# A change to a kernel

A Trainium2 kernel in Tile for eight cores. Each change is traced through the code before it is run; then its result is given, and at the end why.

## The inputs

From the reference program:

~~~python
kernel_name = 'mk_seq_postln_d1_jaxref_r8_26aad3'
_drawn_inputs = setup_float32
def setup_float32(seed: int=0):
    np.random.seed(seed)
    _w = jnp.asarray
    def _L0_attn_setup():
        import jax, jax.numpy as jnp
        import numpy as np
        import math
        NUM_HEADS = 8
        D_HEAD = 128
        DEPTH = 1
        LAMBDA_INIT = 0.8 - 0.6 * math.exp(-0.3 * DEPTH)
        EPS = 1e-05
        key = jax.random.key(0)
        ks = jax.random.split(key, 10)
        B, N, D = (2, 256, 128)
        s = 0.02
        return {'X': jax.random.normal(ks[0], (B, N, D), jnp.float32), 'Wq': jax.random.normal(ks[1], (2 * D_HEAD * NUM_HEADS, D), jnp.float32) * s, 'Wk': jax.random.normal(ks[2], (2 * D_HEAD * NUM_HEADS, D), jnp.float32) * s, 'Wv': jax.random.normal(ks[3], (2 * D_HEAD * NUM_HEADS, D), jnp.float32) * s, 'Wo': jax.random.normal(ks[4], (D, 2 * D_HEAD * NUM_HEADS), jnp.float32) * s, 'lambda_q1': jax.random.normal(ks[5], (NUM_HEADS, D_HEAD), jnp.float32) * 0.1, 'lambda_k1': jax.random.normal(ks[6], (NUM_HEADS, D_HEAD), jnp.float32) * 0.1, 'lambda_q2': jax.random.normal(ks[7], (NUM_HEADS, D_HEAD), jnp.float32) * 0.1, 'lambda_k2': jax.random.normal(ks[8], (NUM_HEADS, D_HEAD), jnp.float32) * 0.1, 'rms_scale': jnp.ones((2 * D_HEAD,), jnp.float32)}
    _L0_attn_in = _L0_attn_setup()
    def _L0_ffn_setup():
        import jax, jax.numpy as jnp
        import numpy as np
        NUM_EXPERTS = 8
        EXPERT_CAPACITY = 2.0
        key = jax.random.key(0)
        k1, k2, k3, k4 = jax.random.split(key, 4)
        B, T, C, H, E = (4, 512, 128, 512, NUM_EXPERTS)
        x = jax.random.normal(k1, (B, T, C), jnp.float32)
        gate_w = jax.random.normal(k2, (C, E), jnp.float32) * 0.02
        w1 = jax.random.normal(k3, (E, C, H), jnp.float32) * 0.02
        w2 = jax.random.normal(k4, (E, H, C), jnp.float32) * 0.02
        return {'x': x, 'gate_w': gate_w, 'w1': w1, 'w2': w2}
    _L0_ffn_in = _L0_ffn_setup()
    _d = {'L0_attn_X': _L0_attn_in['X'], 'L0_attn_Wq': _L0_attn_in['Wq'], 'L0_attn_Wk': _L0_attn_in['Wk'], 'L0_attn_Wv': _L0_attn_in['Wv'], 'L0_attn_Wo': _L0_attn_in['Wo'], 'L0_attn_lambda_q1': _L0_attn_in['lambda_q1'], 'L0_attn_lambda_k1': _L0_attn_in['lambda_k1'], 'L0_attn_lambda_q2': _L0_attn_in['lambda_q2'], 'L0_attn_lambda_k2': _L0_attn_in['lambda_k2'], 'L0_attn_rms_scale': _L0_attn_in['rms_scale'], 'L0_ffn_gate_w': _L0_ffn_in['gate_w'], 'L0_ffn_w1': _L0_ffn_in['w1'], 'L0_ffn_w2': _L0_ffn_in['w2']}
    _x0 = _d['L0_attn_X']
    _d['L0_attn_X'] = jax.random.normal(jax.random.fold_in(jax.random.key(0), 1), (2, 1024, 128), dtype=_x0.dtype)
    del _x0
    return _d
def setup_float32(seed=0):
    import zlib
    import numpy as np
    out = dict(_drawn_inputs(seed))
    spreads = {'L0_attn_rms_scale': (1.0, 0.2)}
    factors = {'L0_attn_lambda_k2': 3.025, 'L0_ffn_gate_w': 5.373, 'L0_ffn_w1': 4.805, 'L0_ffn_w2': 4.739}
    for name, (base, spread) in spreads.items():
        noise = np.random.default_rng([zlib.crc32(name.encode()), seed]).standard_normal(out[name].shape)
        drawn = base * np.exp(spread * noise) if base else spread * noise
        out[name] = jnp.asarray(drawn.astype(out[name].dtype))
    for name, factor in factors.items():
        out[name] = (out[name] * factor).astype(out[name].dtype)
    return out
def setup_inputs():
    return {k: jnp.asarray(v).astype(jnp.bfloat16) for k, v in setup_float32(0).items()}
~~~

## The kernel

This version passes the check below.

~~~python
import math
import concourse.bass as bass
from concourse import mybir
from concourse.masks import make_identity
F32 = mybir.dt.float32
F16 = mybir.dt.float16
BF = mybir.dt.bfloat16
ALU = mybir.AluOpType
ACTF = mybir.ActivationFunctionType
ENG = mybir.EngineType
LAMBDA_INIT = 0.8 - 0.6 * math.exp(-0.3)
SCALE = 1.0 / math.sqrt(128.0)
EPS = 1e-5
GROUP = [list(range(8))]
ROUNDS = 4
CAND = 32
WAYS = CAND + 1
def input_shard_spec():
    return {"L0_attn_X": ("core_a", None, None)}
def kernel(tc, ins, outs):
    nc = tc.nc
    with tc.manual_schedule(engines={ENG.PE, ENG.Activation, ENG.DVE, ENG.Pool, ENG.SP}):
        kernel_body(tc, nc, ins, outs)
def kernel_body(tc, nc, ins, outs):
    X = ins["L0_attn_X"]
    out = outs[0]
    with tc.sbuf_pool(name="cst", bufs=1) as cst, tc.sbuf_pool(name="work", bufs=3) as work:
        wqo = cst.tile([128, 2, 128], BF, name="wqo")
        wko = cst.tile([128, 2, 128], BF, name="wko")
        wvo = cst.tile([128, 2, 128], BF, name="wvo")
        woo = cst.tile([128, 128, 2], BF, name="woo")
        wq0 = cst.tile([128, 2, 128], BF, name="wq0")
        wk0 = cst.tile([128, 2, 128], BF, name="wk0")
        xk = cst.tile([128, 8, 128], BF, name="xk")
        w1 = cst.tile([128, 8, 512], BF, name="w1")
        w2 = cst.tile([128, 8, 4, 128], BF, name="w2")
        gw = cst.tile([128, 8], BF, name="gw")
        gs = cst.tile([128, 2], BF, name="gs")
        lam4 = cst.tile([8, 4, 128], BF, name="lam4")
        Wq, Wk, Wv, Wo = (ins["L0_attn_W" + c] for c in "qkvo")
        pairs = "(p j) d -> p j d"
        warm = cst.tile([128, 256], BF, name="warm")
        idb = cst.tile([128, 128], BF, name="idb")
        nc.sync.dma_start(out=wq0[:], in_=Wq[0:256, :].rearrange(pairs, j=2))
        nc.scalar.dma_start(out=wk0[:], in_=Wk[0:256, :].rearrange(pairs, j=2))
        nc.sync.dma_start(out=xk[:], in_=X[0].rearrange("(p t) d -> p t d", t=8))
        nc.vector.memset(warm[:], 0.0)
        make_identity(nc, idb[:])
        nc.scalar.preload_act_table_set("natural_log_exp_and_others")
        pid_sp = nc.sync.partition_id()
        pid_act = nc.scalar.partition_id()
        hrow = bass.ds(pid_sp * 256, 256)
        hrow_act = bass.ds(pid_act * 256, 256)
        nc.sync.dma_start(out=wqo[:], in_=Wq[hrow, :].rearrange(pairs, j=2))
        nc.sync.dma_start(out=wko[:], in_=Wk[hrow, :].rearrange(pairs, j=2))
        nc.scalar.dma_start(out=woo[:], in_=Wo[:, hrow_act].rearrange("d (p j) -> d p j", j=2))
        nc.scalar.dma_start(out=wvo[:], in_=Wv[hrow_act, :].rearrange(pairs, j=2))
        nc.gpsimd.dma_start(out=gw[:], in_=ins["L0_ffn_gate_w"][:, :])
        nc.gpsimd.dma_start(out=gs[:], in_=ins["L0_attn_rms_scale"].rearrange("(p j) -> p j", j=2))
        for i, n in enumerate(("lambda_q1", "lambda_k1", "lambda_q2", "lambda_k2")):
            nc.sync.dma_start(out=lam4[:, i], in_=ins["L0_attn_" + n][:, :])
        idf = cst.tile([128, 128], F32, name="idf")
        idh = cst.tile([128, 136], F16, name="idh")
        onesf = cst.tile([128, 128], F32, name="onesf")
        onesb = cst.tile([128, 128], BF, name="onesb")
        onesh = cst.tile([128, 128], F16, name="onesh")
        mhalf = cst.tile([128, 2], F32, name="mhalf")
        epst = cst.tile([128, 1], F32, name="epst")
        xk1 = cst.tile([128, 8, 130], BF, name="xk1")
        nc.vector.memset(onesb[:], 1.0)
        nc.vector.memset(onesf[:], 1.0)
        nc.vector.memset(onesh[:], 1.0)
        nc.vector.memset(mhalf[:], -0.5)
        nc.vector.memset(epst[:], EPS)
        nc.vector.memset(xk1[:, :, 128:130], 1.0)
        ci = cst.tile([128, CAND], mybir.dt.int32, name="ci")
        cio = cst.tile([128, ROUNDS, CAND], F32, name="cio")
        nc.vector.tensor_copy(idf[:], idb[:])
        nc.vector.tensor_copy(idh[:, 0:128], idb[:])
        nc.gpsimd.tensor_copy(xk1[:, 0:4, 0:128], xk[:, 0:4])
        nc.gpsimd.tensor_copy(xk1[:, 4:8, 0:128], xk[:, 4:8])
        nc.gpsimd.iota(ci[:], [[1, CAND]], base=1, channel_multiplier=0)
        for r in range(ROUNDS):
            nc.gpsimd.tensor_scalar(cio[:, r], ci[:], float(WAYS) ** -(r + 1), None, op0=ALU.mult)
        xoT = cst.tile([128, 256], BF, name="xoT")
        xT = cst.tile([128, 8, 128], BF, name="xT")
        M0 = cst.tile([128, 256], F16, name="M0")
        ownM = cst.tile([128, 256], F16, name="ownM")
        ownG = cst.tile([128, 264], F16, name="ownG")
        allM = cst.tile([128, 8, 256], F16, name="allM")
        allG = cst.tile([128, 8, 264], F16, name="allG")
        QT = cst.tile([128, 8, 512], F16, name="QT")
        nlam = cst.tile([128, 8], F32, name="nlam")
        acc = cst.tile([128, 2, 136], F32, name="acc")
        gsf = cst.tile([128, 2], F32, name="gsf")
        gwc = cst.tile([128, 8], F32, name="gwc")
        gwl = cst.tile([128, 8], F16, name="gwl")
        woT = cst.tile([128, 2, 136], F16, name="woT")
        pid = nc.vector.partition_id()
        own_t = bass.ds((pid % 4) * 2, 2)
        x1 = cst.tile([128, 2, 128], F32, name="x1")
        x1b = cst.tile([128, 2, 128], BF, name="x1b")
        x1T = cst.tile([128, 256], BF, name="x1T")
        p = cst.tile([128, 2, 8], F32, name="p")
        pall = cst.tile([128, 8, 16], F32, name="pall")
        pown = cst.tile([128, 8, 2], F32, name="pown")
        tall = cst.tile([128, 8, 2], F32, name="tall")
        wm = cst.tile([128, 2, 8], F32, name="wm")
        z = cst.tile([128, 2, 128], F32, name="z")
        fin = cst.tile([128, 2, 128], BF, name="fin")
        allo = cst.tile([128, 8, 256], BF, name="allo")
        with tc.psum_pool(name="pS", bufs=3) as pS, tc.psum_pool(name="pU", bufs=3) as pU, tc.psum_pool(
            name="pM", bufs=1
        ) as pM:
            def misc(shape, dt, tag="mA", name="misc"):
                return pM.tile(shape, dt, tag=tag, name=name)
            def heat(n):
                t = pU.tile([128, 256], F32, tag="U", name="heat")
                for _ in range(n):
                    nc.tensor.matmul(t[:], lhsT=warm[:, 0:128], rhs=warm[:], start=True, stop=True)
            def maps(dst, wq, wk):
                ts = [misc([128, 128], F32, tag=tag, name="pmap") for tag in ("mA", "mB")]
                for j in range(2):
                    for m in range(2):
                        nc.tensor.matmul(
                            ts[m][:], lhsT=wq[m * 64 : m * 64 + 64, j], rhs=wk[m * 64 : m * 64 + 64, j],
                            start=(j == 0), stop=(j == 1),
                        )
                nc.scalar.copy(dst[:, 0:128], ts[0][:])
                nc.vector.tensor_copy(dst[:, 128:256], ts[1][:])
            def own_maps():
                maps(ownM, wqo, wko)
            def own_gate():
                nc.vector.tensor_copy(gsf[:], gs[:])
                t = misc([128, 8], F32, tag="mB", name="pgm")
                nc.tensor.matmul(t[:], lhsT=onesb[:], rhs=gw[:], start=True, stop=True)
                nc.vector.scalar_tensor_tensor(
                    out=gwc[:], in0=t[:], scalar=-1.0 / 128, in1=gw[:], op0=ALU.mult, op1=ALU.add
                )
                nc.vector.tensor_copy(idh[:, 128:136], gwc[:])
            def own_wo():
                t = misc([128, 2, 136], F32, tag="mA", name="pwo")
                for j in range(2):
                    nc.tensor.matmul(t[:, j], lhsT=woo[:, :, j], rhs=idh[:], start=True, stop=True)
                for j in range(2):
                    nc.vector.tensor_scalar(
                        woT[:, j], t[:, j], gsf[:, j : j + 1], 1.0 - LAMBDA_INIT, op0=ALU.mult, op1=ALU.mult
                    )
            def own_gn():
                t = misc([128, 264], F32, tag="mB", name="pgn")
                for j in range(2):
                    nc.tensor.matmul(t[:, 0:128], lhsT=wvo[:, j], rhs=wvo[:, j], start=(j == 0), stop=(j == 1))
                for j in range(2):
                    nc.tensor.matmul(t[:, 128:264], lhsT=wvo[:, j], rhs=woT[:, j], start=(j == 0), stop=(j == 1))
                nc.vector.tensor_copy(ownG[:], t[:])
            pid_pe = nc.tensor.partition_id()
            heat(5)
            maps(M0, wq0, wk0)
            heat(2)
            own_gate()
            tq = pS.tile([128, 2, 128], BF, tag="S", name="pxo")
            for j in range(2):
                nc.tensor.transpose(
                    tq[:, j], xk[:, bass.ds((pid_pe % 4) * 2 + j, 1), :].rearrange("p o d -> p (o d)"), idb[:]
                )
            nc.vector.tensor_copy(xoT[:], tq[:].rearrange("p j q -> p (j q)"))
            def emit_q(h, src):
                if h == 0:
                    for m, eng in ((0, nc.scalar.copy), (1, nc.vector.tensor_copy)):
                        t = misc([128, 256], F32, tag="mA" if m == 0 else "mB", name="pq0")
                        nc.tensor.matmul(
                            t[:], lhsT=src[:, m * 128 : m * 128 + 128], rhs=xoT[:], start=True, stop=True
                        )
                        eng(QT[:, h, m * 256 : m * 256 + 256], t[:])
                    return
                t = pS.tile([128, 512], F32, tag="S", name="pq")
                for m in range(2):
                    nc.tensor.matmul(
                        t[:, m * 256 : m * 256 + 256], lhsT=src[:, m * 128 : m * 128 + 128], rhs=xoT[:],
                        start=True, stop=True,
                    )
                nc.vector.tensor_copy(QT[:, h], t[:])
            tk = [pS.tile([128, 4, 128], BF, tag="S", name="pxk") for _ in range(2)]
            for k in range(4):
                nc.tensor.transpose(tk[0][:, k], xk[:, k], idb[:])
            nc.scalar.copy(xT[:, 0:2], tk[0][:, 0:2])
            emit_q(0, M0)
            nc.scalar.copy(xT[:, 2:4], tk[0][:, 2:4])
            own_maps()
            for k in range(4):
                nc.tensor.transpose(tk[1][:, k], xk[:, 4 + k], idb[:])
            nc.vector.tensor_copy(xT[:, 4:8], tk[1][:])
            ls = cst.tile([8, 2], F32, name="ls")
            le = cst.tile([8, 2], F32, name="le")
            def lam_a():
                pr = work.tile([8, 128], F32, name="pr")
                for i in range(2):
                    nc.vector.tensor_tensor_reduce(
                        out=pr[:], in0=lam4[:, 2 * i], in1=lam4[:, 2 * i + 1], scale=1.0, scalar=0.0,
                        op0=ALU.mult, op1=ALU.add, accum_out=ls[:, i : i + 1],
                    )
                nc.scalar.activation(le[:], ls[:], ACTF.Exp)
                nc.vector.tensor_tensor(gwl[:], gwc[:], idh[:, 128:136], op=ALU.subtract)
            def lam_b():
                nl8 = cst.tile([8, 1], F32, name="nl8")
                nc.vector.scalar_tensor_tensor(
                    out=nl8[:], in0=le[:, 1:2], scalar=-LAMBDA_INIT, in1=le[:, 0:1], op0=ALU.add, op1=ALU.subtract
                )
                dl = cst.tile([8, 8], F32, name="dl")
                nc.vector.tensor_scalar(dl[:], idf[0:8, 0:8], nl8[:], None, op0=ALU.mult)
                t = misc([128, 3, 8], F32, name="plam")
                nc.tensor.matmul(t[:, 0], lhsT=onesf[0:8, :], rhs=dl[:], start=True, stop=True)
                for j in range(2):
                    for k, g in enumerate((idh[:, 128:136], gwl[:])):
                        nc.tensor.matmul(
                            t[:, 1 + j], lhsT=xoT[:, j * 128 : j * 128 + 128], rhs=g, start=(k == 0), stop=(k == 1),
                        )
                nc.vector.tensor_copy(nlam[:], t[:, 0])
                nc.vector.tensor_copy(acc[:, :, 128:136], t[:, 1:3])
                nc.vector.tensor_copy(acc[:, :, 0:128], xk[:, own_t])
            U = {}
            E = {}
            PP = {}
            def qk(i):
                h, kt = divmod(i, 8)
                s = pS.tile([128, 512], F32, tag="S", name="S")
                if h < 7:
                    nc.tensor.matmul(s[:], lhsT=xT[:, kt], rhs=QT[:, h], start=True, stop=True)
                else:
                    j, u = divmod(kt, 4)
                    qv = QT[:, h].rearrange("p (m j q) -> p m j q", m=2, j=2)[:, :, j]
                    for k in range(2):
                        nc.tensor.matmul(
                            s[:, k * 256 : k * 256 + 256].rearrange("p (m q) -> p m q", m=2),
                            lhsT=xT[:, 2 * u + k], rhs=qv, start=True, stop=True,
                        )
                e = work.tile([128, 4, 128], F16, tag="E", bufs=8, name="E")
                nc.scalar.activation(e[:].rearrange("p a q -> p (a q)"), s[:], ACTF.Exp, scale=SCALE)
                E[i] = e
            def pv(i):
                h, kt = divmod(i, 8)
                if kt == 0:
                    U[h] = [pU.tile([128, 2, 129], F32, tag="U", name="U") for _ in range(2)]
                e = E.pop(i)
                if h < 7:
                    todo = [(j, m, kt, m * 2 + j) for j in range(2) for m in range(2)]
                else:
                    j, u = divmod(kt, 4)
                    todo = [(j, m, 2 * u + k, k * 2 + m) for k in range(2) for m in range(2)]
                for j, m, k, a in todo:
                    nc.tensor.matmul(
                        U[h][j][:, m], lhsT=e[:, a], rhs=xk1[:, k, 0:129],
                        start=(k == 0 and m == 0), stop=(k == 7 and m == 1), skip_group_check=True,
                    )
            def us_copy(h):
                us = work.tile([128, 2, 2, 129], F32, tag="us", name="us")
                for j in range(2):
                    nc.vector.tensor_copy(us[:, j], U[h][j][:])
                PP[h] = [us]
            def norm(h, us, js, P):
                rs = {}
                t1 = {}
                for j in js:
                    rs[j] = work.tile([128, 2], F32, tag="rs%d" % j, name="rs")
                    nc.vector.reciprocal(rs[j][:], us[j][:, :, 128])
                for j in js:
                    t1[j] = work.tile([128, 128], F32, tag="t1%d" % j, name="t1")
                    nc.vector.tensor_scalar(
                        t1[j][:], us[j][:, 1, 0:128], rs[j][:, 1:2], nlam[:, h : h + 1], op0=ALU.mult, op1=ALU.mult
                    )
                for j in js:
                    nc.vector.scalar_tensor_tensor(
                        out=P[:, j], in0=us[j][:, 0, 0:128], scalar=rs[j][:, 0:1], in1=t1[j][:],
                        op0=ALU.mult, op1=ALU.add,
                    )
            def post_norm(h):
                P = work.tile([128, 2, 128], F16, tag="P", name="P")
                norm(h, [PP[h][0][:, j] if h < 6 else U[h][j][:] for j in range(2)], (0, 1), P)
                PP[h] = [P]
            def post_t(h):
                P = PP[h][0]
                tp = misc([128, 2, 128], F16, tag="mA", name="tp")
                for j in range(2):
                    nc.tensor.transpose(tp[:, j], P[:, j], idh[:, 0:128])
                PT = work.tile([128, 2, 128], F16, tag="PT", name="PT")
                nc.scalar.copy(PT[:], tp[:])
                PP[h].append(PT)
            def post_gn(h):
                P, PT = PP[h]
                ss = work.tile([128, 2], F32, tag="ss", name="ss")
                gns = []
                for j in range(2):
                    gn = misc([128, 264], F32, tag="mA" if j == 0 else "mB", name="gn")
                    nc.tensor.matmul(gn[:], lhsT=PT[:, j], rhs=allG[:, h], start=True, stop=True)
                    gns.append(gn)
                for j in range(2):
                    junk = work.tile([128, 128], F32, tag="junk", name="junk")
                    nc.vector.tensor_tensor_reduce(
                        out=junk[:], in0=gns[j][:, 0:128], in1=P[:, j], scale=1.0 / 256, scalar=EPS,
                        op0=ALU.mult, op1=ALU.add, accum_out=ss[:, j : j + 1],
                    )
                r = work.tile([128, 2], F32, tag="r", name="r")
                nc.gpsimd.tensor_tensor(r[:], ss[:], mhalf[:], op=ALU.pow)
                PP[h] = [gns, r]
            def post_acc(h):
                gns, r = PP[h]
                for j in range(2):
                    nc.vector.scalar_tensor_tensor(
                        out=acc[:, j], in0=gns[j][:, 128:264], scalar=r[:, j : j + 1], in1=acc[:, j],
                        op0=ALU.mult, op1=ALU.add,
                    )
            P7 = work.tile([128, 2, 128], F16, tag="P", name="P")
            PT7 = work.tile([128, 2, 128], F16, tag="PT", name="PT")
            ss7 = work.tile([128, 2], F32, tag="ss", name="ss")
            r7 = work.tile([128, 2], F32, tag="r", name="r")
            st = work.tile([128, 2, 6], F32, tag="st", name="st")
            mv = work.tile([128, 2, 2], F32, tag="mv", name="mv")
            rstd = work.tile([128, 2], F32, name="rstd1")
            gn7 = {}
            def last_norm(j):
                norm(7, [U[7][k][:] for k in range(2)], (j,), P7)
            def last_t(j):
                tp = pS.tile([128, 128], F16, tag="S", name="tp7")
                nc.tensor.transpose(tp[:], P7[:, j], idh[:, 0:128])
                nc.scalar.copy(PT7[:, j], tp[:])
            def last_gn(j):
                gn = gn7[j] = pS.tile([128, 264], F32, tag="S", name="gn7")
                nc.tensor.matmul(gn[:], lhsT=PT7[:, j], rhs=allG[:, 7], start=True, stop=True)
            def last_ss(j):
                junk = work.tile([128, 128], F32, tag="junk", name="junk")
                nc.vector.tensor_tensor_reduce(
                    out=junk[:], in0=gn7[j][:, 0:128], in1=P7[:, j], scale=1.0 / 256, scalar=EPS,
                    op0=ALU.mult, op1=ALU.add, accum_out=ss7[:, j : j + 1],
                )
            def last_r(j):
                nc.scalar.activation(r7[:, j : j + 1], ss7[:, j : j + 1], ACTF.Ln)
                nc.scalar.activation(r7[:, j : j + 1], r7[:, j : j + 1], ACTF.Exp, scale=-0.5)
            def last_acc(j):
                nc.vector.scalar_tensor_tensor(
                    out=acc[:, j], in0=gn7[j][:, 128:264], scalar=r7[:, j : j + 1], in1=acc[:, j],
                    op0=ALU.mult, op1=ALU.add,
                )
                nc.vector.bn_stats(st[:, j], acc[:, j, 0:128])
                nc.vector.bn_aggr(mv[:, j], st[:, j])
                nc.scalar.activation(rstd[:, j : j + 1], mv[:, j, 1:2], ACTF.Ln, bias=epst[:])
                nc.scalar.activation(rstd[:, j : j + 1], rstd[:, j : j + 1], ACTF.Exp, scale=-0.5)
            NT = 64
            LAG = 3
            for i in range(NT):
                h, kt = divmod(i, 8)
                qk(i)
                if i == 0:
                    own_wo()
                if i == 2:
                    own_gn()
                    with tc.collective(replica_groups=GROUP, shared_outs=[allM[:], allG[:]], sems=2) as cc:
                        rm, rg = cc.sems
                        cc.remote_dma_broadcast_einops(allM[:], ownM[:], remote_sem=rm, repeat="R p f -> S p R f")
                        cc.remote_dma_broadcast_einops(allG[:], ownG[:], remote_sem=rg, repeat="R p f -> S p R f")
                        cc.wait_inc(rm, 16, acquire=[allM[:]])
                        cc.wait_inc(rg, 16, acquire=[allG[:]])
                if i == 7:
                    lam_a()
                if i == 9:
                    lam_b()
                if i >= LAG:
                    pv(i - LAG)
                if 1 <= h < 7:
                    if kt == 2:
                        us_copy(h - 1)
                    if kt == 2 and h >= 2:
                        post_t(h - 2)
                    if kt == 3:
                        emit_q(h + 1, allM[:, h + 1])
                    if kt == 4:
                        if h >= 2:
                            post_gn(h - 2)
                        post_norm(h - 1)
                        if h >= 2:
                            post_acc(h - 2)
                if i == 5:
                    emit_q(1, allM[:, 1])
                if h == 7:
                    if kt == 0:
                        post_t(5)
                    if kt == 2:
                        post_gn(5)
                        post_norm(6)
                    if kt == 3:
                        post_acc(5)
                    if kt == 6:
                        post_t(6)
                        last_norm(0)
                if i == 12:
                    nc.vector.memset(w1[0:1, 0, 0:1], 0.0)
                    nc.vector.memset(w2[0:1, 0, 0, 0:1], 0.0)
                    nc.sync.dma_start(out=w1[:], in_=ins["L0_ffn_w1"].rearrange("e c h -> c e h"))
                    nc.sync.dma_start(out=w2[:], in_=ins["L0_ffn_w2"].rearrange("e (p k) c -> p e k c", k=4))
            post_gn(6)
            pv(NT - 3)
            pv(NT - 2)
            last_t(0)
            pv(NT - 1)
            last_gn(0)
            heat(5)
            last_norm(1)
            last_t(1)
            last_ss(0)
            last_r(0)
            heat(2)
            last_gn(1)
            heat(18)
            post_acc(6)
            last_ss(1)
            last_r(1)
            last_acc(0)
            last_acc(1)
        mxn = work.tile([128, 2], F32, name="mxn")
        d = work.tile([128, 2, 8], F32, name="d")
        nc.vector.tensor_reduce(mxn[:], acc[:, :, 128:136], axis=mybir.AxisListType.X, op=ALU.max)
        nc.vector.tensor_tensor(
            d[:], acc[:, :, 128:136], mxn[:].unsqueeze(2).to_broadcast([128, 2, 8]), op=ALU.subtract
        )
        se = work.tile([128, 2], F32, name="se")
        pe = work.tile([128, 2, 8], F32, name="pe")
        nc.vector.tensor_tensor(d[:], d[:], rstd[:].unsqueeze(2).to_broadcast([128, 2, 8]), op=ALU.mult)
        nc.scalar.activation(pe[:], d[:], ACTF.Exp)
        for j in range(2):
            nc.vector.tensor_scalar(
                x1b[:, j], acc[:, j, 0:128], mv[:, j, 0:1], rstd[:, j : j + 1], op0=ALU.subtract, op1=ALU.mult
            )
        nc.vector.tensor_reduce(se[:], pe[:], axis=mybir.AxisListType.X, op=ALU.add)
        rse = work.tile([128, 2], F32, name="rse")
        nc.vector.reciprocal(rse[:], se[:])
        nc.vector.tensor_tensor(p[:], pe[:], rse[:].unsqueeze(2).to_broadcast([128, 2, 8]), op=ALU.mult)
        with tc.collective(replica_groups=GROUP, shared_outs=[pall[:]], sems=1) as cc:
            (recv,) = cc.sems
            cc.remote_dma_broadcast_einops(
                pall[:], p[:].rearrange("p j e -> p (j e)"), remote_sem=recv, repeat="R p f -> S p R f"
            )
            cc.wait_inc(recv, 16, acquire=[pall[:]])
        with tc.psum_pool(name="pg", bufs=1, reuse_waits="tile") as pg, tc.psum_pool(
            name="ph", bufs=3, reuse_waits="tile"
        ) as ph, tc.psum_pool(name="py", bufs=1, reuse_waits="tile") as py:
            t = pg.tile([128, 256], BF, tag="g0", name="x1Tp")
            for j in range(2):
                nc.tensor.transpose(t[:, j * 128 : j * 128 + 128], x1b[:, j], idb[:])
            nc.vector.tensor_copy(x1T[:], t[:])
            for j in range(2):
                nc.gpsimd.tensor_scalar(
                    x1[:, j], acc[:, j, 0:128], mv[:, j, 0:1], rstd[:, j : j + 1], op0=ALU.subtract, op1=ALU.mult
                )
            Ys = cst.tile([128, 8, 2, 128], BF, name="Ys")
            hts = {}
            Y = {}
            def ytile(e, j):
                if e < 6:
                    if e % 2 == 0 and j == 0:
                        Y[e // 2] = py.tile([128, 2, 2, 128], F32, tag="Y%d" % (e // 2), name="Y")
                    return Y[e // 2][:, e % 2, j]
                if e == 6:
                    Y[3 + j] = py.tile([128, 2, 128], F32, tag="Y%d" % j, name="Y")
                return Y[3 + j][:, e % 2]
            def f1(e, k2):
                if k2 == 0:
                    hts[e] = work.tile([128, 4, 256], BF, tag="hT", name="hT")
                t = ph.tile([128, 2, 256], F32, tag="h", name="h")
                for k in range(2):
                    nc.tensor.matmul(
                        t[:, k], lhsT=w1[:, e, bass.ds(2 * k2 + k, 128, 4)], rhs=x1T[:], start=True, stop=True
                    )
                nc.scalar.activation(hts[e][:, 2 * k2 : 2 * k2 + 2], t[:], ACTF.Gelu)
            def f2(e, j):
                y = ytile(e, j)
                for k in range(4):
                    nc.tensor.matmul(
                        y, lhsT=hts[e][:, k, j * 128 : j * 128 + 128], rhs=w2[:, e, k],
                        start=(k == 0), stop=(k == 3),
                    )
            def ys(g):
                nc.scalar.copy(Ys[:, 2 * g : 2 * g + 2], Y[g][:])
            resid = {}
            base = {}
            kks = {}
            cmps = {}
            def search_init():
                for b in range(2):
                    resid[b] = work.tile([128, 8], F32, tag="resid%d" % b, name="resid")
                    nc.vector.tensor_copy(
                        resid[b][:].rearrange("p (r j) -> p r j", j=2),
                        pall[:].rearrange("p r (j e) -> p r j e", j=2)[:, 4 * b : 4 * b + 4, :, bass.ds(pid, 1)]
                        .rearrange("p r j o -> p r (j o)"),
                    )
            def search_cmp(r, b):
                cmp = cmps[b] = work.tile([128, 8, CAND], F16, tag="cmp%d" % b, name="cmp")
                nc.vector.tensor_tensor(
                    cmp[:], resid[b][:].unsqueeze(2).to_broadcast([128, 8, CAND]),
                    cio[:, r].unsqueeze(1).to_broadcast([128, 8, CAND]), op=ALU.is_ge,
                )
            def search_cnt(r, b):
                step = float(WAYS) ** -(r + 1)
                cmp = cmps[b]
                cnt = pg.tile([128, CAND], F32, tag="g%d" % b, name="cnt")
                for k in range(8):
                    nc.tensor.matmul(cnt[:], lhsT=onesh[:], rhs=cmp[:, k], start=(k == 0), stop=(k == 7))
                kk = work.tile([128, 1], F32, tag="kk%d" % b, name="kk")
                cj = work.tile([128, CAND], F32, tag="cj", name="cj")
                nc.vector.tensor_scalar(cj[:], cnt[:], 255.5, 0.0, op0=ALU.is_ge, op1=ALU.add, accum_out=kk[:])
                if r + 1 < ROUNDS:
                    ksn = work.tile([128, 1], F32, tag="ks%d" % b, name="ks")
                    new = work.tile([128, 8], F32, tag="resid%d" % b, name="resid")
                    nc.vector.scalar_tensor_tensor(
                        out=new[:], in0=kk[:].to_broadcast([128, 8]), scalar=-step, in1=resid[b][:],
                        op0=ALU.mult, op1=ALU.add,
                    )
                    resid[b] = new
                    nc.gpsimd.tensor_scalar(ksn[:], kk[:], step, base.get(b, 0.0), op0=ALU.mult, op1=ALU.add)
                    base[b] = ksn[:, 0:1]
                else:
                    nc.vector.tensor_scalar(thr2[:, b : b + 1], kk[:], step, base[b], op0=ALU.mult, op1=ALU.add)
            thr2 = cst.tile([128, 2], F32, name="thr2")
            def heat2(n):
                t = py.tile([128, 256], F32, tag="Y2", name="heat2")
                for _ in range(n):
                    nc.tensor.matmul(t[:], lhsT=warm[:, 0:128], rhs=warm[:], start=True, stop=True)
            def thresholds():
                with tc.collective(replica_groups=GROUP, shared_outs=[tall[:]], sems=1) as cc:
                    (recv,) = cc.sems
                    cc.remote_dma_broadcast_einops(tall[:], thr2[:], remote_sem=recv, repeat="R p f -> S p R f")
                    cc.wait_inc(recv, 16, acquire=[tall[:]])
                tv = tall[:, :, bass.ds(pid // 4, 1)].rearrange("p e o -> p o e").to_broadcast([128, 2, 8])
                nc.vector.tensor_tensor(wm[:], p[:], tv, op=ALU.is_ge)
                nc.vector.tensor_tensor(wm[:], wm[:], p[:], op=ALU.mult)
            search_init()
            search_cmp(0, 0)
            search_cmp(0, 1)
            f1(0, 0)
            f1(0, 1)
            f1(1, 0)
            heat2(4)
            for n in range(3, 20):
                if n < 16:
                    f1(n // 2, n % 2)
                if 3 <= n < 3 + 2 * ROUNDS:
                    r, b = divmod(n - 3, 2)
                    search_cnt(r, b)
                    if r + 1 < ROUNDS:
                        search_cmp(r + 1, b)
                m = n - 4
                if m >= 0:
                    f2(m // 2, m % 2)
                    if m in (3, 7, 11):
                        ys(m // 4)
                if n == 3 + 2 * ROUNDS:
                    thresholds()
            D = cst.tile([128, 2, 8, 128], F16, name="D")
            def diag(j, e, eng):
                if eng is nc.scalar:
                    nc.scalar.activation(D[:, j, e], idh[:, 0:128], ACTF.Copy, scale=wm[:, j, e : e + 1])
                else:
                    eng.tensor_scalar(D[:, j, e], idh[:, 0:128], wm[:, j, e : e + 1], None, op0=ALU.mult)
            nc.scalar.preload_act_table_set("natural_log_exp_and_others")
            for j in range(2):
                for e in range(8):
                    diag(j, e, nc.gpsimd if e == 7 else nc.vector)
            for j in range(2):
                nc.vector.tensor_copy(Ys[:, 6:8, j], Y[3 + j][:])
            zp = [pg.tile([128, 128], F32, tag="g%d" % j, name="zp") for j in range(2)]
            st = work.tile([128, 2, 6], F32, tag="st", name="st2")
            mv = work.tile([128, 2, 2], F32, tag="mv", name="mv2")
            rstd = work.tile([128, 2], F32, name="rstd2")
            for es in ((0, 6), (6, 8)):
                for j in range(2):
                    for e in range(*es):
                        nc.tensor.matmul(zp[j][:], lhsT=D[:, j, e], rhs=Ys[:, e, j], start=(e == 0), stop=(e == 7))
            for j in range(2):
                nc.vector.tensor_tensor(z[:, j], zp[j][:], x1[:, j], op=ALU.add)
            for j in range(2):
                nc.vector.bn_stats(st[:, j], z[:, j])
            for j in range(2):
                nc.vector.bn_aggr(mv[:, j], st[:, j])
            nc.scalar.activation(rstd[:], mv[:, :, 1], ACTF.Ln, bias=epst[:])
            nc.scalar.activation(rstd[:], rstd[:], ACTF.Exp, scale=-0.5)
            for j in range(2):
                nc.vector.tensor_scalar(
                    fin[:, j], z[:, j], mv[:, j, 0:1], rstd[:, j : j + 1], op0=ALU.subtract, op1=ALU.mult
                )
        with tc.collective(replica_groups=GROUP, shared_outs=[allo[:]], sems=1) as cc:
            (recv,) = cc.sems
            cc.remote_dma_broadcast_einops(
                allo[:], fin[:].rearrange("p j d -> p (j d)"), remote_sem=recv, repeat="R p f -> S p R f"
            )
            cc.wait_inc(recv, 16, acquire=[allo[:]])
        nc.sync.dma_start(
            out=out.rearrange("b (p c j) d -> p b c (j d)", c=4, j=2),
            in_=allo[:].rearrange("p (b c) f -> p b c f", b=2),
        )
~~~

## The check

Each version is built for the chip and then run in the instruction-level simulator with its race detector on. The run must end, and the outputs must be finite and agree with the reference within bounds. A version can fail by a data race, a semaphore race, a deadlock, NaN or inf, wrong values, a read of memory that it has not written, or a refusal by the build. The simulator fills memory that was never written with NaN and refuses most reads of bytes that still belong to an earlier tile. Tile gives a tile its slot at its first write; tiles of one tag take their slots in the order in which the code first writes them, while other ready work may be reordered; a deadlock over slots is found when the kernel is built. The race detector takes semaphore waits and drains, with what follows from them, as order. Queue order serves between TensorE's matmuls and transposes, except in the row-tile case below; on another engine it does not order a compute instruction's write after an earlier compute instruction's read, whatever the distance. It also counts as data races, when nothing orders them, two engines on one PSUM bank and 32-partition quadrant, reads included; two matmuls from different row tiles of one tiling mode into one bank and quadrant; and two Pool instructions in which different Q7 cores both read or both write the same 16 partitions, the cores being counted from each operand's start partition. A wait on an engine's compute instruction covers its earlier compute instructions. Most reads of SBUF or PSUM bytes last written under another tensor's name are refused, padding included.

## Change 1, to the kernel above

~~~diff
--- before.py
+++ after.py
@@ -1,6 +1,7 @@
 import math
 import concourse.bass as bass
 from concourse import mybir
+from concourse.libnrt import PhysicalAddress, get_dma_mask_from_physical, logical_to_physical_core_id
 from concourse.masks import make_identity
 F32 = mybir.dt.float32
 F16 = mybir.dt.float16
@@ -587,10 +588,21 @@
                 )
         with tc.collective(replica_groups=GROUP, shared_outs=[allo[:]], sems=1) as cc:
             (recv,) = cc.sems
-            cc.remote_dma_broadcast_einops(
-                allo[:], fin[:].rearrange("p j d -> p (j d)"), remote_sem=recv, repeat="R p f -> S p R f"
-            )
-            cc.wait_inc(recv, 16, acquire=[allo[:]])
+            for arm in tc.SwitchCoreId([ENG.Pool]):
+                rank = arm.logical % 8
+                chip = [
+                    PhysicalAddress.from_phys(
+                        logical_to_physical_core_id(arm.logical - rank + r, arm.node_id_4), node_id=arm.node_id_4
+                    )
+                    for r in range(8)
+                ]
+                masks = [get_dma_mask_from_physical(c.phys, chip[0].phys) for c in chip]
+                cc.remote_dma(
+                    allo[:, rank], fin[:].rearrange("p j d -> p (j d)"), remote_sem=recv, pid=chip[0].pnc,
+                    routing_id=chip[0].rid, dma_engine_mask=masks[rank],
+                )
+                if rank == 0:
+                    cc.wait_inc(recv, sum(bin(m).count("1") for m in masks), acquire=[allo[:]])
         nc.sync.dma_start(
             out=out.rearrange("b (p c j) d -> p b c (j d)", c=4, j=2),
             in_=allo[:].rearrange("p (b c) f -> p b c f", b=2),
~~~

### Trace

1. The diff, hunk by hunk.
   - Hunk 1 adds an import of `PhysicalAddress`, `get_dma_mask_from_physical` and `logical_to_physical_core_id`. It touches no buffer.
   - Hunk 2 replaces the last broadcast of `fin` into `allo`. In its place stand a switch over core ids on Pool, one `cc.remote_dma` per arm into `allo[:, rank]` at `chip[0]`, and a `wait_inc` on `recv` in the rank 0 arm only. Buffers: `fin` [128,2,128] BF, `allo` [128,8,256] BF. Semaphore: `recv`. No PSUM bank, pool tag or tile shape changes.
   - The output `nc.sync.dma_start` after the collective is unchanged context.

2. Shapes and operand legality. The source `fin[:].rearrange("p j d -> p (j d)")` is [128,256] BF. The destination `allo[:, rank]` of a [128,8,256] BF tile is [128,256] BF, so counts and dtype agree: 256 × 2 = 512 bytes in each partition. Both are SBUF and no PSUM is involved. There is no cast, and partition is dim 0 on both sides. The operands are legal.

3. Destination slots. Rank 0 writes `allo[:,0]` at core 0 (bytes 0 to 511 of each partition), rank 3 writes `allo[:,3]` (1536 to 2047), and rank 7 writes `allo[:,7]` (3584 to 4095). The eight slices are disjoint and cover all 4096 bytes. On core 0 no two senders share bytes, and the layout equals the one the output DMA unpacks, `"p (b c) f -> p b c f"` with b=2, c=4: rank 5 is b=1, c=1, as before. Core 0's data is laid out correctly.

4. Does the address arithmetic in an arm name the right core? `rank = arm.logical % 8`, and `arm.logical - rank + r` runs over the eight logical ids of the group: for arm 0 that is 0..7, for arm 3 it is 3-3+r = 0..7, and for arm 7 it is 0..7. `chip[0]` is therefore logical core 0 in each of arms 0 to 7, and `pid=chip[0].pnc` with `routing_id=chip[0].rid` names it. Whether `pnc` and `rid` are the exact fields wanted is in a library not printed; nothing shown contradicts them.

5. Semaphore count on core 0. Can the wait be met early or never? The old wait was 16 for eight senders. The new one is `sum(bin(m).count("1") for m in masks)`, where `masks[r]` is computed from sender r to `chip[0]`. Sender `rank` uses `dma_engine_mask=masks[rank]`. The Trainium skill's DMA page says that each participating engine's last descriptor posts a strongly ordered +1, landing only after that engine's data. With one post per bit of the mask, the total from eight senders is the sum of the bit counts, and only the full sum meets the wait. Each of arms 0 to 7 computes the same list, since `chip` is the same list in each. How `cc.remote_dma` counts a mask is not printed, but the arithmetic is consistent. No early pass is visible on core 0.

6. Is the semaphore shared with another wait? `recv` belongs to this collective alone (`sems=1`), and on core 0 there is one wait with one target. Cores 1 to 7 receive no increments, since every sender targets `chip[0]`, and have no wait in their arms. No core is left waiting on an increment that does not come, so no hang follows from these lines.

7. Who may write core 0's `allo` early? `shared_outs=[allo[:]]` keeps its place at the collective's head, and `allo` is a `cst` tile with bufs=1 and its own name, not used earlier. A remote write arriving ahead of core 0's own progress meets no earlier reader of `allo`. The source `fin` is written by two DVE `tensor_scalar` instructions before the collective; the new operand names `fin[:]` whole, so Tile sees the dependency just as it did before.

8. Who writes `allo` on cores 1 to 7? The lines that name `allo` are `allo = cst.tile([128, 8, 256], BF, name="allo")`, the `shared_outs` list, the `remote_dma` destination, the acquire, and the output DMA's `in_=allo[:]`. The removed `remote_dma_broadcast_einops` carried `repeat="R p f -> S p R f"`, delivering each sender's row to every S. The removed `cc.wait_inc(recv, 16, acquire=[allo[:]])` ran on every core. Now only core 0 is a destination. On core 5, say, its own `fin` goes to core 0's `allo[:,5]`; not even its own slice is stored locally. No memset of `allo` exists. All 4096 bytes per partition stay unwritten on seven cores.

9. Does a guard keep those cores from reading it? The output DMA stands after the `with tc.collective` block, outside the `for arm` loop:
   `nc.sync.dma_start(out=out.rearrange(...), in_=allo[:]...)`.
   It has no condition on rank, so cores 1 to 7 issue it too, reading 128 × 4096 bytes that were never written and storing them into their own full `out`. Core 0 reads after its wait; the others have no delivery to wait for. Those bytes are the simulator's NaN fill, and they go straight to an output.

10. Could those outputs not matter? `input_shard_spec` shards only `L0_attn_X`, and no printed line says that `out` is taken from core 0 alone. If only core 0's output were compared and a plain NaN copy on other cores were tolerated, the version would pass. That is not shown. The read itself occurs regardless of which output is compared.

11. Is it rather a data race? On cores 1 to 7 there is no writer of `allo`, so no pair of accesses exists. On core 0 the eight writes are ordered before the read by the acquire. No PSUM access moved, and space is unchanged.

12. Weighing. Addresses, slices and the semaphore sum hold for core 0. The certain finding on every schedule is step 9: seven cores read `allo` without any write to it. It is met first as a read of never-written memory, with NaN in the outputs as its consequence. The forecast is failure by that read; the remaining chance of a pass rests on the check looking at core 0 alone.

Verdict before the run: it reads memory that it has not written, or goes out of bounds (chance of passing: 34 in 100).

### Result

The version read memory that it had not written, or went out of bounds.

~~~text
concourse.bass_interp.WorkerFailure: Worker process crashed during simulation: 5 (exit code 1), 8 (exit code 1)
Worker 5 raised RuntimeError: Attempt to read data for sbuf tensor allo_190 (id: 53) accessed memory that's uninitialized
(The other workers' errors are in this exception's `raised`, and on stderr.)
~~~

## Trying a fix

Steps 8 and 9 found it: `allo_190` (id 53) is the tile `allo`, read uninitialized by `nc.sync.dma_start` in worker 5; worker 8's error is not printed. The gather to rank 0 can stay; the store needs the same rank guard as the wait.

~~~diff
--- before.py
+++ after.py
@@ -604,6 +604,8 @@
                 if rank == 0:
                     cc.wait_inc(recv, sum(bin(m).count("1") for m in masks), acquire=[allo[:]])
-        nc.sync.dma_start(
-            out=out.rearrange("b (p c j) d -> p b c (j d)", c=4, j=2),
-            in_=allo[:].rearrange("p (b c) f -> p b c f", b=2),
-        )
+        for arm in tc.SwitchCoreId([ENG.SP]):
+            if arm.logical % 8 == 0:
+                nc.sync.dma_start(
+                    out=out.rearrange("b (p c j) d -> p b c (j d)", c=4, j=2),
+                    in_=allo[:].rearrange("p (b c) f -> p b c f", b=2),
+                )
~~~

Only rank 0 now reads `allo`, ordered by the acquire and so after the full count of `recv`; the seven cores without deliveries skip the store. The new risk is that their `out` stays unwritten, which fails if every core's output is compared. Empty arms in a switch on SP are a smaller risk, as is the unprinted counting of the masks. No space changes. A pass is somewhat more likely than not. Chance of passing: 56 in 100.

The patched version passed the check.

The run confirms that the guarded store removes the refused read, that the switch on SP builds with empty arms, and that the check accepts seven cores whose `out` is never stored; it was not run on a chip. The patch cures the read and keeps the gather to core 0. It gives up the copies of the result that cores 1 to 7 stored before. Whether anything uses them is not printed.

## Why change 1 failed

The rule is the checker's: most reads of memory never written are refused, this store's read of `allo` among them, whichever output is compared. Before the change, the broadcast gave every core all eight rows, and its later reads of `allo` waited for 16. The count alone would not protect them: the join pads it on cores without deliveries. On a chip the read would copy leftover bytes into seven cores' `out` (not run); harm is unclear.

The trace in hindsight. The forecast was right, and steps 8 and 9 decided it by the missing writer and the unguarded store. In step 8, "ran on every core" is false of `cc.wait_inc`, which by default executes nothing; later accesses of `allo` wait. In step 6, "receive no increments" holds of remote ones only, since the join pads the count on cores 1 to 7; its conclusion that no core hangs stands. In step 9 "they go straight to an output" and in step 12 "NaN in the outputs as its consequence" are false, since the simulator stopped at the read. Step 12's "rests on the check looking at core 0 alone" is false too: the refusal comes whichever output is compared, as step 10's last sentence implies. Steps 4 and 5 rested on library functions that are not printed; the patched version keeps those lines and passes, which settles them for the simulator. Step 10's doubt is settled for this check: the patched version passes although cores 1 to 7 store nothing into `out`.

To carry over. When a broadcast is replaced by a send to one core, check which later reads of the destination still run on the cores that no longer receive.
